# A change to a kernel

A Trainium2 kernel in raw Bass. Each change is traced through the code before it is run; then its result is given, and at the end why.

## The inputs

From the reference program:

~~~python
kernel_name = 'mk_seq_postln_d1_jaxref_r4_a786d5'
_drawn_inputs = setup_inputs
def setup_inputs(seed: int=0):
    np.random.seed(seed)
    _w = jnp.asarray
    def _L0_attn_setup():
        import jax, jax.numpy as jnp
        import numpy as np
        B, N, E, H = (2, 512, 256, 16)
        D = E // H
        LN_EPS = 1e-05
        key = jax.random.key(seed)
        k1, k2 = jax.random.split(key)
        x = jax.random.normal(k1, (B, N, E), dtype=jnp.float32)
        gamma = jnp.ones((E,), dtype=jnp.float32)
        beta = jnp.zeros((E,), dtype=jnp.float32)
        w_qkv = jax.random.normal(k2, (3 * E, E), dtype=jnp.float32) * E ** (-0.5)
        return {'x': x, 'gamma': gamma, 'beta': beta, 'w_qkv': w_qkv}
    _L0_attn_in = _L0_attn_setup()
    def _L0_ffn_setup():
        import jax, jax.numpy as jnp
        import numpy as np
        D_IN, D_HID = (256, 1024)
        def _ternary(key, shape):
            return jax.random.randint(key, shape, -1, 2).astype(jnp.float32)
        def _tlin(x, w, s):
            return jnp.einsum('bsi,oi->bso', x, w) * s
        key = jax.random.key(seed)
        ks = jax.random.split(key, 12)
        inv = lambda fan: 1.0 / np.sqrt(fan).astype(np.float32)
        return {'x': jax.random.normal(ks[0], (4, 512, D_IN), dtype=jnp.float32), 'w1_w': _ternary(ks[1], (D_HID, D_IN)), 'w1_s': jax.random.uniform(ks[2], (D_HID,), dtype=jnp.float32) * inv(D_IN), 'w2_w': _ternary(ks[3], (D_HID, D_IN)), 'w2_s': jax.random.uniform(ks[4], (D_HID,), dtype=jnp.float32) * inv(D_IN), 'h1_w': _ternary(ks[5], (D_HID, D_HID)), 'h1_s': jax.random.uniform(ks[6], (D_HID,), dtype=jnp.float32) * inv(D_HID), 'h2_w': _ternary(ks[7], (D_HID, D_HID)), 'h2_s': jax.random.uniform(ks[8], (D_HID,), dtype=jnp.float32) * inv(D_HID), 'w3_w': _ternary(ks[9], (D_IN, D_HID)), 'w3_s': jax.random.uniform(ks[10], (D_IN,), dtype=jnp.float32) * inv(D_HID)}
    _L0_ffn_in = _L0_ffn_setup()
    _d = {'L0_attn_x': _L0_attn_in['x'], 'L0_attn_gamma': _L0_attn_in['gamma'], 'L0_attn_beta': _L0_attn_in['beta'], 'L0_attn_w_qkv': _L0_attn_in['w_qkv'], 'L0_ffn_w1_w': _L0_ffn_in['w1_w'], 'L0_ffn_w1_s': _L0_ffn_in['w1_s'], 'L0_ffn_w2_w': _L0_ffn_in['w2_w'], 'L0_ffn_w2_s': _L0_ffn_in['w2_s'], 'L0_ffn_h1_w': _L0_ffn_in['h1_w'], 'L0_ffn_h1_s': _L0_ffn_in['h1_s'], 'L0_ffn_h2_w': _L0_ffn_in['h2_w'], 'L0_ffn_h2_s': _L0_ffn_in['h2_s'], 'L0_ffn_w3_w': _L0_ffn_in['w3_w'], 'L0_ffn_w3_s': _L0_ffn_in['w3_s']}
    _x0 = _d['L0_attn_x']
    _d['L0_attn_x'] = jax.random.normal(jax.random.fold_in(jax.random.key(seed), 1), (1, 4096, 256), dtype=_x0.dtype)
    del _x0
    return _d
def setup_inputs(seed=0):
    import zlib
    import numpy as np
    out = dict(_drawn_inputs(seed))
    spreads = {'L0_attn_gamma': (1.0, 0.2), 'L0_attn_beta': (0.0, 0.1)}
    factors = {'L0_ffn_w1_w': 8.0,
     'L0_ffn_w1_s': 8.0,
     'L0_ffn_w2_w': 8.0,
     'L0_ffn_w2_s': 8.0,
     'L0_ffn_h1_w': 8.0,
     'L0_ffn_h1_s': 8.0,
     'L0_ffn_h2_w': 8.0,
     'L0_ffn_h2_s': 8.0,
     'L0_ffn_w3_w': 8.0,
     'L0_ffn_w3_s': 8.0}
    for name, (base, spread) in spreads.items():
        noise = np.random.default_rng([zlib.crc32(name.encode()), seed]).standard_normal(out[name].shape)
        drawn = base * np.exp(spread * noise) if base else spread * noise
        out[name] = jnp.asarray(drawn.astype(out[name].dtype))
    for name, factor in factors.items():
        out[name] = (out[name] * factor).astype(out[name].dtype)
    return out
~~~

## The kernel

This version passes the check below. Parts that the changes do not touch are left out, as marked.

~~~python
import math
import concourse.bass as bass
from concourse import mybir
from contextlib import ExitStack
fp32 = mybir.dt.float32
fp32r = mybir.dt.float32r
bf16 = mybir.dt.bfloat16
int32 = mybir.dt.int32
ALU = mybir.AluOpType
ACT = mybir.ActivationFunctionType
AX = mybir.AxisListType
S, E, H, FF = 4096, 256, 16, 1024
D = E // H
P = 128
# ... lines 15 to 17 left out
TI = QB // P
G, GH = 4, 4
GE = GH * D
NB = G * NJ
VH = 2 * GH
# ... lines 23 to 27 left out
VW = D + 1
# ... lines 29 to 33 left out
NX = 6
# ... lines 35 to 39 left out
LENGTHS = {"qk": (1900, 1100), "v": (1900, 500), "maxT": (600, 500), "acc": (600, 400), "direct": (1750, 1200)}
DEVIATIONS = ((0, 1), (1, 3), (3, NJ))
WARM = 5
INTRO_UNITS = 6
# ... lines 44 to 48 left out
COPIED = ("norm", "qk", "v", "maxT", "acc", "acc_copy")
INTRO_QK = 2
# ... lines 51 to 56 left out
    on = t - TI * (B % NJ)
# ... lines 58 to 70 left out
class Schedule:
    def __init__(self):
# ... lines 73 to 77 left out
        after, turns, last = {}, {}, {}
        for B in range(INTRO_QK + 1, NB):
            first = next(s for s, items in enumerate(per_step) if any(b == B for b, _ in items))
            ahead, s = 0.0, first
# ... lines 82 to 85 left out
            assert s < first
# ... lines 87 to 90 left out
        for B in range(1, NB):
            turns.setdefault(START[B] - MAX_AHEAD + 1, []).append(("maxT", B))
            if B // NJ % 2 == 0:
                after.setdefault(START[B] - MAX_AHEAD, []).append(("v", v_unit(B)))
            last.setdefault(START[B] - MAX_AHEAD, []).append(("neg", B))
# ... lines 96 to 100 left out
        for s, (B, t) in enumerate(STEPS):
            self.ops += [("score", s, 0), ("score", s, 1)]
            units = []
            for item in per_step[s]:
                units.append(("unit",) + item)
                if item[1] == len(maxima_of(item[0])) - 1:
                    units.append(("rowmax", item[0]))
# ... lines 108 to 117 left out
        self.ops += [("x1_turn",), ("av", len(STEPS) - 2), ("av", len(STEPS) - 1), ("acc_copy", NB - 1),
                     ("first", 0), ("acc", NB - 1), ("out", NB - 1)]
        self.ops += [("first", n) for n in range(1, FIRST)]
# ... lines 121 to 123 left out
        self.relay, after = {}, False
# ... lines 125 to 141 left out
        return (1, 0) if (B, n) in self.relay else (0, 1)
    def take_banks(self):
# ... lines 144 to 146 left out
        def take(use):
            nonlocal now
            kept = {("acc", NB - 1): FIRST, ("x1_turn", 0): 2, ("x1_turn", 1): 2}.get(use, 0)
            n = use[1] if use[0] == "first" else min(range(kept, NRING), key=lambda n: back[n])
# ... lines 151 to 157 left out
        for op in self.ops:
# ... lines 159 to 187 left out
            if op[0] == "first":
# ... lines 189 to 198 left out
    def intro(self):
        ops = self.ops
        first = [("unit", 0, n) for n in range(len(maxima_of(0)))]
        second = [("unit", 1, n) for n in range(INTRO_UNITS)]
        half = len(first) // 2
# ... lines 204 to 206 left out
        ops += first[:half] + [("direct", 1, 0)] + first[half:] + [("rowmax", 0), ("neg", 0)]
        ops += [("stat", c) for c in range(4, NJ)] + [("direct", 1, 1), ("norm", 2), ("direct", 1, 2), ("maxT", 0),
                ("direct", 1, 3), ("qk", 2), ("v", 0)] + second + [("inverse", 2)]
# ... lines 210 to 239 left out
    def count(self):
        self.bank, self.former = self.take_banks()
        self.order = {kind: [op[1] for op in self.ops if op[0] == kind] for kind in ("qk", "v", "maxT", "acc", "norm")}
        for kind in ("qk", "v", "maxT", "acc"):
            first = INTRO_QK if kind == "qk" else 0
            assert self.order[kind] == list(range(first, NU if kind == "v" else NB)), kind
PLAN = Schedule()
def block_kernel(nc, x, gamma, beta, wqk, wv, w1, s1, w2, s2, h1w, h1s, h2w, h2s, w3, s3, out):
    with ExitStack() as ctx:
        def sb(name, shape, dt=fp32):
            return ctx.enter_context(nc.sbuf_tensor(name, shape, dt))
# ... lines 251 to 255 left out
        early = [part.rearrange("p s a q -> p (s a q)").rearrange("p (c f) -> p c f", c=w.shape[0] // P)
                 for part, w in ((KB[:, 0:2, :, :], w1), (KB[:, 2:4, :, :], w2), (QX[:, 0:2, :, :], w3))]
# ... lines 258 to 281 left out
def attend(nc, x, gamma, beta, wqk, wv, xres, ident, eps, KB, QX, banks, ff_weights, low_bits, early, x1T, x1_mean,
           x1_rstd, ff_scales, scales, w3_scale, first_done):
    with ExitStack() as ctx:
        def sem(name):
            return ctx.enter_context(nc.semaphore(name))
        def sb(name, shape, dt=fp32):
            return ctx.enter_context(nc.sbuf_tensor(name, shape, dt))
        xnT = sb("xnT", [P, EC, S])
        xn_one = sb("xn", [P, TI, E])
        KA = sb("KA", [P, NKA, 2, QB], fp32r)
        QA = sb("QA", [P, NQA, 2, QB], fp32r)
        MR = sb("MR", [P, NM, QB], bf16)
        ones = sb("ones", [P, 2, P], bf16)
        V = sb("V", [P, NV * TI, VH, VW])
        PR = sb("PR", [P, NPB, GH, QB])
        wg = sb("wg", [P, 2, EC, 2 * GE])
        wvg = sb("wvg", [P, G // 2, EC, 2 * GE])
        qk_hi = sb("qk_hi", [P, QB], fp32r)
        qk_lo = sb("qk_lo", [P, QB], fp32r)
        qk_sb = sb("qk_sb", [P, QB])
        acc_sb = sb("acc_sb", [P, QB])
        mx_sb = sb("mx_sb", [P, NRB, QB])
        pm = sb("pm", [P, 2, TI, 2, 2, NJ])
        rowmax = sb("rowmax", [P, NX, TI, 2, 2])
        mneg = sb("mneg", [P, TI, P], bf16)
        mrest = sb("mrest", [P, TI, 2, 2])
        ident_r = sb("ident_r", [P, P], bf16)
        row_of = sb("row_of", [P, 2, P], bf16)
        mask_of = sb("mask_of", [P, 2, P], bf16)
# ... lines 311 to 317 stand in the diff
        sign = sb("sign", [P, 2])
        table = sb("table", [P, 1])
        picked = sb("picked", [P, 2])
        gb = sb("gb", [P, 2, EC])
        stats = sb("stats", [P, TI, 6])
        mv = sb("mv", [P, NJ, TI, 2])
        std = sb("std", [P, NJ, TI, 1])
        rstd = sb("rstd", [P, NJ, TI, 1])
        low_part = sb("low_part", [P, 1])
        low_max = sb("low_max", [P, 1], int32)
        xn_two = PR[:, NPB - 1, :, :].rearrange("p h q -> p (h q)").rearrange("p (c i e) -> p c i e", c=2, i=TI)
        w_rows = PR[:, 0, 0:2, :].rearrange("p h q -> p (h q)").rearrange("p (x y c f) -> p x y c f", x=2, y=2, c=EC)
        direct_buffers = ((qk_hi, qk_sb), (qk_lo, acc_sb))
        chunks = [xnT[:, 0, WC * slot:WC * (slot + 1)].bitcast(int32) for slot in range(2)]
        low_row = below[0:1, 0:P]
        ored = xnT[:, 1, 0:WC].bitcast(int32)
# ... lines 334 to 338 left out
        consts = sem("consts")
        picked_done = sem("picked_done")
        ones_done = sem("ones_done")
# ... lines 342 to 350 left out
        stat_done = sem("stat_done")
        std_done = sem("std_done")
        rstd_done = sem("rstd_done")
        xn_done = sem("xn_done")
        xnt_ready = sem("xnt_ready")
        xnt_done = sem("xnt_done")
        qk_ready = sem("qk_ready")
        hi_done = sem("hi_done")
        qk_copied = sem("qk_copied")
        lo_done = sem("lo_done")
        hi_stacked = sem("hi_stacked")
        lo_stacked = sem("lo_stacked")
        v_ready = sem("v_ready")
        v_done = sem("v_done")
        mx_ready = sem("mx_ready")
        mx_done = sem("mx_done")
        rowmax_done = sem("rowmax_done")
        mx_copied = sem("mx_copied")
        mneg_part = sem("mneg_part")
        mneg_done = sem("mneg_done")
        mt_ready = sem("mt_ready")
        mrow_done = sem("mrow_done")
        st_ready = sem("st_ready")
        exp_done = sem("exp_done")
        cut_done = sem("cut_done")
        av_done = sem("av_done")
# ... lines 377 to 383 stand in the diff
        x1_stat = sem("x1_stat")
        x1_root = sem("x1_root")
        x1_done = sem("x1_done")
        x1t_ready = sem("x1t_ready")
        x1t_hi = sem("x1t_hi")
        x1t_lo = sem("x1t_lo")
        chunk_load = [sem(f"chunk_load{i}") for i in range(2)]
        or_done = sem("or_done")
        row_load = sem("row_load")
        scale_load = sem("scale_load")
        def k_slot(B):
            n = B % NK
            return KA[:, n, :, :] if n < NKA else KB[:, n - NKA, :, :]
        def q_slot(B):
            n = B % NQ
# ... lines 399 to 405 left out
        def ring_bank(*use):
            return banks[PLAN.bank[use]]
        def st_count(s, h):
            return GH * s + h + 1
# ... lines 410 to 419 left out
        for B, t in STEPS:
# ... lines 421 to 429 left out
        def _(sp):
            def stack(B):
                if B >= NQ:
                    sp.wait_ge(st_ready, st_count(START[B - NQ + 1] - 1, GH - 1))
                if B >= NK:
                    last = B - NK - (B - NK) % NJ + NJ - 1
                    t = min(TI * ((B - NK) % NJ) + TI, steps_of(last)) - 1
                    sp.wait_ge(st_ready, st_count(START[last] + t, GH - 1))
# ... lines 438 to 443 left out
            def fill(B, a, part, q_rows, k_rows, done):
                for to, at, stacked_rows in ((q_slot(B), 0, q_rows), (k_slot(B), GE, k_rows)):
                    for r in stacked_rows:
                        lo = HALF * a + D * r
                        sp.dma_start(to[lo:lo + D, :, :].rearrange("d p q -> d (p q)").bitcast(fp32),
                                     part[at + 2 * D * a:at + 2 * D * (a + 1), :].bitcast(fp32)).then_inc(done, 16)
# ... lines 450 to 477 left out
            sp.dma_start(w3_scale[:, :], ff_scales[4].rearrange("(o e) -> o e", o=1).broadcast_to([P, E]))\
# ... lines 479 to 489 left out
            sp.wait_ge(hi_stacked, stack_count(NB - 1))
            sp.wait_ge(lo_stacked, stack_count(NB - 1))
            for g in range(2, G):
                sp.wait_ge(wg_load[g], 16)
        @block.gpsimd
        def _(pool):
            pool.memset(ident[:, :], 0.0).then_inc(zeroed, 1)
            pool.memset(below[:, :], 0.0).then_inc(zeroed, 1)
            pool.memset(qscale[:, :], float(D) ** -0.5).then_inc(zeroed, 1)
            pool.memset(eps[:, :], EPS).then_inc(consts, 1)
            pool.wait_ge(zeroed, 3)
            pool.affine_select(out=ident[:, :], in_=ident[:, :], compare_op=ALU.not_equal, fill=1.0, base=0,
                               pattern=[[-1, P]], channel_multiplier=1).then_inc(consts, 1)
            pool.affine_select(out=below[:, :], in_=below[:, :], compare_op=ALU.is_ge, fill=MASK, base=QB - P,
                               pattern=[[-1, QB]], channel_multiplier=1).then_inc(consts, 1)
            pool.affine_select(out=qscale[:, :], in_=qscale[:, :], compare_op=ALU.is_gt, fill=1.0, base=GE,
                               pattern=[[0, 1]], channel_multiplier=-1).then_inc(consts, 1)
            pool.memset(V[:, :, :, D:VW], 1.0).then_inc(consts, 1)
            pool.memset(mneg[:, :, :], 0.0).then_inc(consts, 1)
            def split(B):
                pool.wait_ge(qk_copied, qk_count(B))
                if B > INTRO_QK:
                    pool.wait_ge(lo_stacked, stack_count(B - 1))
                pool.tensor_tensor(qk_lo[:, :], qk_sb[:, :], qk_hi[:, :].bitcast(fp32), ALU.subtract)\
                    .then_inc(lo_done, 1)
            def normalise(c):
                pool.wait_ge(rstd_done, 3)
                pool.wait_ge(xnt_ready, EC * c)
                for i in range(TI):
                    pool.tensor_scalar(xn_of(c)[:, i, :], xres[:, TI * c + i, :], mv[:, c, i, 0:1],
                                       rstd[:, c, i, :], ALU.subtract, ALU.mult).then_inc(xn_done, 1)
            def direct(B, k):
                p, side = divmod(k, 2)
                n = 4 * B + k
                hi, whole = direct_buffers[n % 2]
                pool.wait_ge(direct_copied, 2 * (n + 1))
                slot = (q_slot(B), k_slot(B))[side]
                pool.tensor_tensor(slot[:, p, :], whole[:, :], hi[:, :].bitcast(fp32), ALU.add).then_inc(direct_done, 1)
            def cut(s):
                off, n = offset(*STEPS[s]), len(parts(*STEPS[s]))
                pool.wait_ge(exp_done, st_count(s, GH - 1))
# ... lines 531 to 541 stand in the diff
                pool.tensor_tensor(own, own, attn, ALU.add)\
                    .then_inc(res_done, 1)
            for op in PLAN.ops:
                if op[0] == "qk":
                    split(op[1])
                if op[0] == "direct":
# ... lines 548 to 553 stand in the diff
                    B, t = STEPS[op[1]]
                    if t >= TI * (B % NJ):
                        cut(op[1])
                    if (B, t) == (NB - 1, 0):
                        for dst, w, loaded in early:
                            pool.dma_start(dst, w.rearrange("(c p) f -> p c f", p=P)).then_inc(loaded, 16)
            for dst, w, loaded in early:
                pool.wait_ge(loaded, 16)
        @block.scalar
        def _(act):
            def deviation(n):
                first, last = DEVIATIONS[n]
                act.wait_ge(stat_done, 2 * TI * last)
                act.activation(std[:, first:last, :, :], mv[:, first:last, :, 1:2], ACT.Sqrt, bias=eps[:, :])\
                   .then_inc(std_done, 1)
                if n == len(DEVIATIONS) - 1:
                    act.activation(table[:, :], eps[:, :], ACT.Exp).then_inc(tabled, 1)
            def direct(B, k):
# ... lines 572 to 577 left out
                act.activation(hi[:, :], ring_bank("direct", B, k)[:, :], ACT.Copy, scale=sign[:, side:side + 1])\
                   .then_inc(direct_copied, 1)
                act.activation(whole[:, :], ring_bank("direct", B, k)[:, :], ACT.Copy, scale=pick[:, side:side + 1])\
                   .then_inc(direct_copied, 1)
            def copy_xnt(c):
                for f in range(EC):
                    act.wait_ge(xnt_ready, EC * c + f + 1)
                    act.activation(xnT[:, f, QB * c:QB * (c + 1)], ring_bank("norm", c, f)[:, :], ACT.Identity,
                                   scale=gb[:, 0, f:f + 1], bias=gb[:, 1, f:f + 1]).then_inc(xnt_done, 1)
            def high_part(B):
# ... lines 588 to 593 left out
                act.activation(qk_hi[:, :], ring_bank("qk", B)[:, :], ACT.Copy,
                               scale=qscale[:, :]).then_inc(hi_done, 1)
                act.activation(qk_sb[:, :], ring_bank("qk", B)[:, :], ACT.Copy, scale=qscale[:, :])\
                   .then_inc(qk_copied, 1)
            def copy_v(u):
# ... lines 599 to 602 left out
                act.activation(V[:, TI * (u % NV):TI * (u % NV + 1), :, 0:D],
                               ring_bank("v", u)[:, :].rearrange("p (i h d) -> p i h d", i=TI, h=VH),
                               ACT.Copy).then_inc(v_done, 1)
            def relay(B, n):
# ... lines 607 to 610 left out
                act.activation(mx_sb[:, k % NRB, :], ring_bank("unit", B, n, 0)[:, :], ACT.Copy).then_inc(mx_copied, 1)
            def copy_max(B):
                act.wait_ge(mt_ready, B + 1)
                if B >= NM:
                    act.wait_ge(st_ready, st_count(START[B - NM + 1] - 1, GH - 1))
                act.activation(MR[:, B % NM, :], ring_bank("maxT", B)[:, :], ACT.Copy).then_inc(mrow_done, 1)
            def exponent(s, p):
# ... lines 618 to 621 left out
                for h in (2 * p, 2 * p + 1):
                    act.wait_ge(st_ready, st_count(s, h))
                    act.activation(PR[:, s % NPB, h, off:QB], ring_bank("score", s, h)[:, off:QB],
# ... lines 625 to 632 left out
            def copy_sums(B):
# ... lines 634 to 636 left out
                turned = ring_bank("acc", B)[:, :].rearrange("p (i h w) -> p i h w", i=TI, h=GH)
                act.activation(sums[:, :, :, :], turned[:, :, :, 0:VW], ACT.Copy).then_inc(sums_done, 1)
            act.wait_ge(consts, 1)
# ... lines 640 to 642 left out
            for side in range(2):
                for c in range(EC):
                    once = wg[:, 0, c, GE * side:GE * (side + 1)].rearrange("e (a d p o) -> e p a o d", a=2, p=2, o=1)
                    for p in range(2):
                        act.activation(w_rows[:, side, p, c, :].rearrange("e (a r d) -> e a r d", a=2, r=4),
                                       once[:, p, :, :, :].broadcast_to([P, 2, 4, D]), ACT.Copy).then_inc(rows_set, 1)
            act.wait_ge(const_load, 32)
            act.wait_ge(consts, 6)
            act.wait_ge(rows_done, 6)
            for op in PLAN.ops:
# ... lines 653 to 662 left out
                if op[0] == "maxT":
# ... lines 664 to 674 left out
        def _(dve):
# ... lines 676 to 684 left out
            def inverse(n):
                first, last = DEVIATIONS[n]
                dve.wait_ge(std_done, n + 1)
                dve.reciprocal(rstd[:, first:last, :, :], std[:, first:last, :, :]).then_inc(rstd_done, 1)
            def normalise(c):
                dve.wait_ge(rstd_done, 1 if c == 0 else 2)
                for i in range(TI):
                    dve.tensor_scalar(xn_of(c)[:, i, :], xres[:, TI * c + i, :], mv[:, c, i, 0:1],
                                      rstd[:, c, i, :], ALU.subtract, ALU.mult).then_inc(xn_done, 1)
            def maximum(B, n):
                i, c, p = maxima_of(B)[n]
                if n == 0 and B >= 2:
                    dve.wait_ge(rowmax_done, B - 1)
                for a in PLAN.heads(B, n):
                    if PLAN.relayed(B, n, a):
                        k = PLAN.relay[B, n]
                        dve.wait_ge(mx_copied, k + 1)
                        dve.reduce_max(pm[:, B % 2, i, a, p, c:c + 1], mx_sb[:, k % NRB, :], AX.X).then_inc(mx_done, 1)
                        continue
                    bank = ring_bank("unit", B, n, a)
                    dve.wait_ge(mx_ready, 2 * PLAN.index[B, n] + a + 1)
                    dve.reduce_max(pm[:, B % 2, i, a, p, c:c + 1], bank[:, 0:max_width(B, i, c)], AX.X).then_inc(mx_done, 1)
            def row_maximum(B):
                last = len(maxima_of(B)) - 1
                dve.wait_ge(mx_done, max(mx_count(B, last, a) for a in range(2)))
                if B >= NX:
# ... lines 711 to 733 stand in the diff
                    dve.bn_stats(stats[:, i, :], xres[:, i, :]).then_inc(x1_stat, 1)
                dve.wait_ge(x1_stat, TI)
                for i in range(TI):
                    dve.bn_aggr(x1_mean[:, i, :], stats[:, i, :]).then_inc(x1_stat, 1)
            def x1_inverse():
                value, turn = std[:, 0, :, :], std[:, 1, :, :]
                dve.wait_ge(x1_stat, 2 * TI)
                dve.tensor_scalar(value, x1_mean[:, :, 1:2], EPS, None, ALU.add).then_inc(x1_root, 1)
                dve.wait_ge(x1_root, 1)
                dve.tensor_scalar(turn.bitcast(int32), value.bitcast(int32), 1, None, ALU.logical_shift_right)\
                   .then_inc(x1_root, 1)
                dve.wait_ge(x1_root, 2)
                dve.tensor_scalar(x1_rstd[:, :, :].bitcast(int32), turn.bitcast(int32), -1.0, ROOT_BITS,
                                  ALU.mult, ALU.add).then_inc(x1_root, 1)
                for n in range(NEWTON):
                    dve.wait_ge(x1_root, 3 * n + 3)
                    dve.scalar_tensor_tensor(out=turn, in0=x1_rstd[:, :, :], scalar=-0.5, in1=x1_rstd[:, :, :],
                                             op0=ALU.mult, op1=ALU.mult).then_inc(x1_root, 1)
                    dve.wait_ge(x1_root, 3 * n + 4)
                    dve.tensor_tensor(turn, turn, value, ALU.mult).then_inc(x1_root, 1)
                    dve.wait_ge(x1_root, 3 * n + 5)
                    dve.scalar_tensor_tensor(out=x1_rstd[:, :, :], in0=turn, scalar=1.5, in1=x1_rstd[:, :, :],
                                             op0=ALU.add, op1=ALU.mult).then_inc(x1_root, 1)
            def x1_normalise():
                dve.wait_ge(x1_root, 3 * NEWTON + 3)
                for i in range(TI):
                    dve.tensor_scalar(xn_one[:, i, :], xres[:, i, :], x1_mean[:, i, 0:1], x1_rstd[:, i, :],
                                      ALU.subtract, ALU.mult).then_inc(x1_done, 1)
            def x1T_parts():
                dve.wait_ge(st_ready, st_count(START[NB - 2] - 1, GH - 1))
                for f in range(EC):
                    dve.wait_ge(x1t_ready, f + 1)
                    dve.tensor_copy(x1T[:, 0, f, :], ring_bank("x1_turn", f)[:, :]).then_inc(x1t_hi, 1)
                    dve.wait_ge(x1t_hi, f + 1)
                    dve.tensor_tensor(x1T[:, 1, f, :], ring_bank("x1_turn", f)[:, :], x1T[:, 0, f, :].bitcast(fp32),
                                      ALU.subtract).then_inc(x1t_lo, 1)
# ... lines 770 to 776 left out
                dve.wait_ge(or_done, n_chunks - 1)
                dve.tensor_scalar(ored, ored, 2 ** LOW_BITS - 1, None, ALU.bitwise_and).then_inc(or_done, 1)
                dve.wait_ge(or_done, n_chunks)
                dve.tensor_reduce(low_max[:, :], ored, axis=AX.X, op=ALU.max).then_inc(or_done, 1)
                dve.wait_ge(or_done, n_chunks + 1)
                dve.tensor_copy(low_part[:, :], low_max[:, :]).then_inc(or_done, 1)
                dve.wait_ge(row_load, 16)
                dve.tensor_reduce(low_bits[:, :], low_row[:, :], axis=AX.X, op=ALU.max).then_inc(or_done, 1)
                dve.wait_ge(or_done, n_chunks + 3)
            def constants():
                dve.memset(ACC[:, :], 0.0).then_inc(acc_zero, 1)
                dve.wait_ge(consts, 2)
                dve.tensor_copy(ident_r[:, :], ident[:, :]).then_inc(ones_done, 1)
                pairs = ident[:, :].rearrange("q (a y p s) -> q p y a s", a=2, p=2, s=4)
                for p in range(2):
                    dve.tensor_reduce(picked[:, p:p + 1], pairs[:, p, 0, :, :], axis=AX.XY, op=ALU.max)\
                       .then_inc(picked_done, 1)
                for p in range(2):
                    dve.wait_ge(picked_done, p + 1)
                    dve.tensor_copy(ones[:, p, :], picked[:, p:p + 1].broadcast_to([P, P])).then_inc(ones_done, 1)
                dve.memset(row_of[:, :, :], 0.0).then_inc(mask_done, 1)
                dve.memset(mask_of[:, :, :], MASK).then_inc(mask_done, 1)
                dve.tensor_reduce(upper[:, :], ident[:, HALF:P], axis=AX.X, op=ALU.max).then_inc(mask_done, 1)
                dve.wait_ge(mask_done, 3)
                dve.wait_ge(consts, 3)
                for half in range(2):
                    own = slice(HALF * half, HALF * (half + 1))
                    dve.tensor_tensor(row_of[:, half, own], ident[:, 0:HALF], ident[:, HALF:P], ALU.add)\
                       .then_inc(mask_done, 1)
                    dve.scalar_tensor_tensor(out=mask_of[:, half, own], in0=below[:, QB - HALF:QB], scalar=upper[:, :],
                                             in1=below[:, QB - P:QB - HALF], op0=ALU.mult, op1=ALU.add)\
                       .then_inc(mask_done, 1)
                by_16 = ident[:, :].rearrange("q (a y d) -> q y a d", y=2, d=D)
                by_32 = ident[:, :].rearrange("q (a y d) -> q y a d", y=2, d=2 * D)
                for side, lows in ((0, by_16), (1, by_32)):
                    dve.tensor_reduce(low_rows[:, side:side + 1], lows[:, 1, :, :], axis=AX.XY, op=ALU.max)\
                       .then_inc(rows_done, 1)
                for side, scale in ((0, float(D) ** -0.5), (1, 1.0)):
                    dve.wait_ge(rows_done, side + 1)
                    dve.tensor_scalar(pick[:, side:side + 1], low_rows[:, side:side + 1], scale, None, ALU.mult)\
                       .then_inc(rows_done, 1)
                    dve.tensor_scalar(sign[:, side:side + 1], low_rows[:, side:side + 1], -2.0 * scale, scale, ALU.mult,
                                      ALU.add).then_inc(rows_done, 1)
            constants()
            dve.wait_ge(consts, 6)
            for op in PLAN.ops:
                if op[0] == "stat":
                    statistics(op[1])
                if op[0] == "inverse":
                    inverse(op[1])
                if op[0] == "scale" and op[1] <= 2:
                    normalise(op[1])
                if op[0] == "unit":
# ... lines 830 to 839 stand in the diff
                    x1_statistics()
                    x1_inverse()
                    x1_normalise()
                if op[0] == "x1_turn":
                    x1T_parts()
        @block.tensor
        def _(pe):
            def ring_free(*use):
                former = PLAN.former[use]
                if former is None:
                    return
                if former[0] == "score":
                    pe.wait_ge(exp_done, st_count(former[1], former[2]))
                if former[0] == "unit":
                    if PLAN.relayed(*former[1:]):
                        pe.wait_ge(mx_copied, PLAN.relay[former[1:3]] + 1)
# ... lines 856 to 865 left out
                if former[0] == "maxT":
                    pe.wait_ge(mrow_done, former[1] + 1)
                if former[0] == "acc":
                    pe.wait_ge(sums_done, former[1] + 1)
                if former[0] == "x1_turn":
                    pe.wait_ge(x1t_lo, former[1] + 1)
            def warm():
                pe.wait_ge(consts, 3)
                for _ in range(WARM):
                    pe.matmul(ring_bank("norm", 0, 0)[:, :], ident[:, :], below[:, :], start=True, stop=True)
            def transpose_xn(c):
                pe.wait_ge(xn_done, TI * (c + 1))
                for f in range(EC):
                    ring_free("norm", c, f)
                    for i in range(TI):
                        last = pe.transpose(ring_bank("norm", c, f)[:, P * i:P * (i + 1)],
                                            xn_of(c)[:, i, P * f:P * (f + 1)], ident[:, :])
                    last.then_inc(xnt_ready, 1)
            def project_qk(B):
# ... lines 885 to 890 left out
                for c in range(EC):
                    last = pe.matmul(ring_bank("qk", B)[:, :], wg[:, g % 2, c, :], xnT[:, c, QB * j:QB * (j + 1)],
                                     start=(c == 0), stop=(c == EC - 1))
                last.then_inc(qk_ready, 1)
            def project_direct(B, k):
# ... lines 896 to 898 left out
                for c in range(EC):
                    last = pe.matmul(ring_bank("direct", B, k)[:, :], w_rows[:, side, p, c, :],
                                     xnT[:, c, QB * B:QB * (B + 1)], start=(c == 0), stop=(c == EC - 1))
                last.then_inc(direct_ready, 1)
            def project_v(u):
# ... lines 904 to 911 left out
                for i in range(TI):
                    at = QB * j + P * i
                    for c in range(EC):
                        last = pe.matmul(ring_bank("v", u)[:, 2 * GE * i:2 * GE * (i + 1)], xnT[:, c, at:at + P],
                                         wvg[:, pair, c, :], start=(c == 0), stop=(c == EC - 1))
                last.then_inc(v_ready, 1)
            def maximum(B, n):
# ... lines 919 to 926 left out
                if (B, n) == (0, 0):
                    pe.wait_ge(mask_done, 7)
                for a in range(2):
                    ring_free("unit", B, n, a)
                    last = pe.matmul(ring_bank("unit", B, n, a)[:, 0:width], q_slot(B)[rows(a), p, P * i:P * (i + 1)],
                                     k_slot(chunk_block(B, c))[rows(a), p, 0:width], start=True, stop=not diagonal)
                    if not diagonal:
                        last.then_inc(mx_ready, 1)
                if diagonal:
                    for half in range(2):
                        for a in range(2):
                            last = pe.matmul(ring_bank("unit", B, n, a)[:, P * i + HALF * half:P * (i + 1)],
                                             row_of[rows(a), half, :], mask_of[rows(a), half, HALF * half:P],
                                             start=False, stop=(half == 1))
                            if half == 1:
                                last.then_inc(mx_ready, 1)
            def transpose_max(B):
                ring_free("maxT", B)
                pe.wait_ge(mneg_done, B + 1)
                for i in range(TI):
                    last = pe.matmul(ring_bank("maxT", B)[:, P * i:P * (i + 1)], mneg[:, i, :], ident_r[:, :],
                                     start=True, stop=True)
                last.then_inc(mt_ready, 1)
            def score(s, p):
                B, t = STEPS[s]
                if t == 0 and p == 0:
                    pe.wait_ge(mrow_done, B + 1)
                for n, (tile, q, at) in enumerate(parts(B, t)):
                    for a in range(2):
                        h = 2 * p + a
                        if n == 0:
                            ring_free("score", s, h)
                        pe.matmul(ring_bank("score", s, h)[:, at:at + QB - q], ones[rows(a), p, :],
                                  MR[rows(a), B % NM, q:QB], start=True, stop=False)
                    keys = slice(P * (tile % TI), P * (tile % TI + 1))
                    for a in range(2):
                        h = 2 * p + a
                        done = pe.matmul(ring_bank("score", s, h)[:, at:at + QB - q],
                                         k_slot(chunk_block(B, tile // TI))[rows(a), p, keys],
# ... lines 966 to 968 left out
            def product(s):
# ... lines 970 to 974 left out
                pe.wait_ge(exp_done, st_count(s, GH - 1))
                if CUTS[s + 1] > CUTS[s]:
                    pe.wait_ge(cut_done, CUTS[s + 1])
                for tile, q, at in parts(B, t):
                    for h in range(GH):
                        last = pe.matmul(ACC[32 * h:32 * h + VW, q:QB],
                                         V[:, v_tile(B, tile), GH * (B // NJ % 2) + h, :],
                                         PR[:, s % NPB, h, at:at + QB - q], start=(t == 0), stop=(t == steps_of(B) - 1))
                last.then_inc(av_done, 1)
            def transpose_x1():
                pe.wait_ge(x1_done, TI)
                for f in range(EC):
                    ring_free("x1_turn", f)
                    for i in range(TI):
                        last = pe.transpose(ring_bank("x1_turn", f)[:, P * i:P * (i + 1)],
                                            xn_one[:, i, P * f:P * (f + 1)], ident[:, :])
                    last.then_inc(x1t_ready, 1)
            def first_unit(n):
# ... lines 993 to 996 left out
                for c in range(EC):
                    if n == 0:
                        pe.wait_ge(x1t_lo, c + 1)
                    if c == 0:
                        ring_free("first", n)
                    for part in range(2):
                        last = pe.matmul(ring_bank("first", n)[:, :], w[:, c, P * o:P * (o + 1)], x1T[:, part, c, :],
                                         start=(c == 0 and part == 0), stop=(c == EC - 1 and part == 1))
                last.then_inc(first_done, 1)
            def transpose_acc(B):
                ring_free("acc", B)
                pe.wait_ge(acc_done, B + 1)
                for i in range(TI):
                    last = pe.transpose(ring_bank("acc", B)[:, P * i:P * (i + 1)], acc_sb[:, P * i:P * (i + 1)],
                                        ident[:, :])
                last.then_inc(at_ready, 1)
            pe.wait_ge(consts, 2)
            pe.wait_ge(ones_done, 3)
            pe.wait_ge(acc_zero, 1)
            for op in PLAN.ops:
# ... lines 1017 to 1030 left out
                if op[0] == "maxT":
# ... lines 1032 to 1040 left out
                if op[0] == "first":
                    first_unit(op[1])
def feed_forward_exact(nc, h1w, h2w, out, xres, ident, eps, banks, x1T, early, early_load, x1_mean, x1_rstd0,
                       s_sb, s3_sb, first_done):
    with ExitStack() as ctx:
        def sem(name):
            return ctx.enter_context(nc.semaphore("e_" + name))
        def sb(name, shape, dt=fp32):
            return ctx.enter_context(nc.sbuf_tensor("e_" + name, shape, dt))
# ... lines 1050 to 1099 left out
        def program():
# ... lines 1101 to 1178 left out
            def _(dve):
# ... lines 1180 to 1187 left out
                def x1_normalise(T):
                    dve.wait_ge(x1_std, T)
                    dve.reciprocal(rstd[:, :, :], std[:, :, :]).then_inc(x1_rstd, 1)
                    dve.wait_ge(x1_rstd, T)
                    for i in range(TI):
                        own = tokens(T)[i]
                        dve.tensor_scalar(own, own, mv[:, i, 0:1], rstd[:, i, :],
                                          ALU.subtract, ALU.mult).then_inc(x1_kept, 1)
# ... lines 1196 to 1200 left out
                def x1T_low(T):
                    for f in range(EC):
                        dve.wait_ge(x1t_hi, EC * (T - 1) + f + 1)
                        dve.tensor_tensor(x1T[:, 1, f, :], x1_rows[:, f, :], x1T[:, 0, f, :].bitcast(fp32), ALU.subtract)\
                           .then_inc(x1t_lo, 1)
                def low_part(u, buffer, c):
                    dve.wait_ge(hi_done, u + 1)
                    dve.tensor_tensor(hid[:, buffer, 1, c, :], tmp[:, u % NTMP, :],
                                      hid[:, buffer, 0, c, :].bitcast(fp32), ALU.subtract).then_inc(parts_done, 1)
                def y_read(T):
                    if T > 0:
                        dve.wait_ge(stored, 16 * T)
                    for i in range(TI):
                        dve.wait_ge(y_ready, TI * T + i + 1)
                        dve.tensor_tensor(y[:, i, :], RING[2 + i][:, 0:E], s3_sb[:, :], ALU.mult).then_inc(y_done, 1)
# ... lines 1216 to 1226 left out
                def y_normalise(T):
                    dve.wait_ge(y_std, T + 1)
                    dve.reciprocal(yrstd[:, :, :], ystd[:, :, :]).then_inc(y_rstd, 1)
                    dve.wait_ge(y_rstd, T + 1)
                    for i in range(TI):
                        last = dve.tensor_scalar(y[:, i, :], y[:, i, :], ymv[:, i, 0:1], yrstd[:, i, :],
                                                 ALU.subtract, ALU.mult)
                    last.then_inc(o_done, 1)
                def keep_first():
                    for i in range(TI):
                        own = tokens(0)[i]
                        dve.tensor_scalar(own, own, x1_mean[:, i, 0:1], x1_rstd0[:, i, :], ALU.subtract, ALU.mult)\
                           .then_inc(x1_kept, 1)
                def y_last(i):
                    T = NB - 1
                    dve.wait_ge(y_ready, TI * T + i + 1)
                    dve.tensor_tensor(y[:, i, :], RING[2 + i][:, 0:E], s3_sb[:, :], ALU.mult).then_inc(y_done, 1)
# ... lines 1244 to 1250 left out
                def normalise_last(i):
                    dve.wait_ge(y_std, NB + i)
                    dve.reciprocal(yrstd[:, i, :], ystd[:, i, :]).then_inc(y_rstd, 1)
                    dve.wait_ge(y_rstd, NB + i)
                    dve.tensor_scalar(y[:, i, :], y[:, i, :], ymv[:, i, 0:1], yrstd[:, i, :],
                                      ALU.subtract, ALU.mult).then_inc(o_done, 1)
                for T in range(NB):
                    if T > 0:
                        y_read(T - 1)
                    for o in range(FC):
                        u = unit(T, o)
                        dve.wait_ge(silu_done, FC * T + o + 1)
                        dve.scalar_tensor_tensor(out=tmp[:, u % NTMP, :], in0=RING[2 * (o % 3) + 1][:, :],
                                                 scalar=s_sb[:, 1, o:o + 1], in1=tmp[:, u % NTMP, :],
                                                 op0=ALU.mult, op1=ALU.mult).then_inc(glu_done, 1)
# ... lines 1266 to 1293 left out
            def _(pe):
                for loaded in early_load:
                    pe.wait_ge(loaded, 16)
                for T in range(NB):
                    for o in range(FIRST // 2 if T == 0 else 0, FC):
# ... lines 1299 to 1302 left out
                        for w, at in ((w1_sb, 0), (w2_sb, 1)):
                            for c in range(EC):
                                if T > 0 and o == 0 and at == 0:
                                    pe.wait_ge(x1t_lo, EC * (T - 1) + c + 1)
                                for part in range(2):
                                    last = pe.matmul(RING[2 * (o % 3) + at][:, :], w[:, c, P * o:P * (o + 1)],
                                                     x1T[:, part, c, :], start=(c == 0 and part == 0),
                                                     stop=(c == EC - 1 and part == 1))
                        last.then_inc(glu_ready, 1)
                    for n in range(2 * FC):
# ... lines 1313 to 1320 left out
                        for c in range(FC):
                            if o == 0:
                                pe.wait_ge(parts_done, unit(T, FC * layer) + c + 1)
                            for part in range(2):
                                last = pe.matmul(RING[(4 + n) % NR][:, :], w[:, c, P * o:P * (o + 1)],
                                                 hid[:, (T + layer) % 2, part, c, :], start=(c == 0 and part == 0),
                                                 stop=(c == FC - 1 and part == 1))
# ... lines 1328 to 1332 left out
                    for i, c in order:
                        if i == 0:
                            pe.wait_ge(parts_done, unit(T, 2 * FC) + c + 1)
                        for part in range(2):
                            last = pe.matmul(RING[2 + i][:, 0:E], hid[:, T % 2, part, c, P * i:P * (i + 1)],
                                             w3_sb[:, c, :], start=(c == 0 and part == 0),
                                             stop=(c == FC - 1 and part == 1))
# ... lines 1340 to 1344 left out
def feed_forward(nc, w1, s1, w2, s2, h1w, h1s, h2w, h2s, w3, s3, out, xres, ident, eps, banks):
    with ExitStack() as ctx:
        sems = []
        def sem(name, kept=False):
            s = ctx.enter_context(nc.semaphore(name))
            if not kept:
                sems.append(s)
            return s
        def sb(name, shape, dt=fp32):
            return ctx.enter_context(nc.sbuf_tensor(name, shape, dt))
# ... lines 1355 to 1399 left out
        def program(b):
# ... lines 1401 to 1444 left out
            def _(dve):
                def layernorm_x1(T):
# ... lines 1447 to 1454 left out
                    dve.reciprocal(rstd[:, :, :], std[:, :, :]).then_inc(x1_rstd, 1)
                    dve.wait_ge(x1_rstd, T + 1)
                    for i in range(TI):
                        dve.tensor_scalar(x1[:, T, i, :], tok[i], mv[:, i, 0:1], rstd[:, i, :],
                                          ALU.subtract, ALU.mult).then_inc(x1_done, 1)
                def gated(T):
                    for o in range(FC):
                        n = FC * T + o
                        dve.wait_ge(silu_done, n + 1)
                        dve.scalar_tensor_tensor(out=hid[:, 0, o, :], in0=RING[2 * (o % 3) + 1][:, :],
                                                 scalar=s_sb[:, 1, o:o + 1], in1=gate[:, n % 2, :],
                                                 op0=ALU.mult, op1=ALU.mult).then_inc(glu_done, 1)
                def residual(T):
                    for i in range(TI):
                        dve.wait_ge(y_ready, TI * T + i + 1)
                        dve.tensor_tensor(y[:, T, i, :], RING[2 + i][:, 0:E], s3_sb[:, :], ALU.mult).then_inc(y_done, 1)
# ... lines 1471 to 1479 left out
                def output(T):
                    dve.wait_ge(y_std, T + 1)
                    dve.reciprocal(yrstd[:, :, :], ystd[:, :, :]).then_inc(y_rstd, 1)
                    dve.wait_ge(y_rstd, T + 1)
                    for i in range(TI):
                        last = dve.tensor_scalar(o_sb[:, T, i, :], y[:, T, i, :], ymv[:, i, 0:1], yrstd[:, i, :],
                                                 ALU.subtract, ALU.mult)
# ... lines 1487 to 1541 left out
        with ExitStack() as ctx_l:
            block = ctx_l.enter_context(nc.Block())
            @block.sync
            def _(sp):
                for v, s in enumerate((s1, s2, h1s, h2s)):
                    sp.dma_start(s_sb[:, v, :], s).then_inc(s_load, 16)
                sp.dma_start(s3_sb[:, :], s3.rearrange("(o e) -> o e", o=1).broadcast_to([P, E])).then_inc(s_load, 16)
# ... lines 1549 to 1559 left out
def kernel(**inputs):
# ... lines 1561 to 1564 left out
    w = _np.asarray(inputs["L0_attn_w_qkv"]).reshape(3, G, 2, 2, D, EC, P)
# ... lines 1566 to 1591 left out
~~~

## The check

Each version is built for the chip and then run in the instruction-level simulator with its race detector on. The run must end, and the outputs must be finite and agree with the reference within bounds. A version can fail by a data race, a semaphore race, a deadlock, NaN or inf, wrong values, a read of memory that it has not written, or a refusal by the build. The simulator fills memory that was never written with NaN and refuses most reads of bytes that still belong to an earlier tile.

## Change 1, to the kernel above

~~~diff
--- before.py
+++ after.py
@@ -311,7 +311,6 @@
         upper = sb("upper", [P, 1])
         below = sb("below", [P, QB])
         sums = sb("sums", [P, TI, GH, VW])
-        recip = sb("recip", [P, TI, GH, 1])
         qscale = sb("qscale", [P, 1])
         low_rows = sb("low_rows", [P, 2])
         pick = sb("pick", [P, 2])
@@ -377,7 +376,6 @@
         acc_done = sem("acc_done")
         at_ready = sem("at_ready")
         sums_done = sem("sums_done")
-        recip_done = sem("recip_done")
         attn_done = sem("attn_done")
         res_done = sem("res_done")
         first_chunk = sem("first_chunk")
@@ -531,11 +529,25 @@
                 corners = PR[:, s % NPB, :, off:off + n * P].rearrange("k h (n q) -> k h n q", n=n)
                 pool.affine_select(out=corners, in_=corners, compare_op=ALU.is_ge, fill=0.0, base=0,
                                    pattern=[[0, GH], [0, n], [1, P]], channel_multiplier=-1).then_inc(cut_done, 1)
+            def negate_maximum(B):
+                pool.wait_ge(rowmax_done, B + 1)
+                if B >= 1:
+                    pool.wait_ge(mt_ready, B)
+                column = mneg[:, :, :].rearrange("q i (a y p s) -> q i a y p s", a=2, p=2, s=4)
+                first, second, third = (column[:, :, :, 0, :, part] for part in range(3))
+                pool.tensor_scalar(first, rowmax[:, B % NX, :, :, :], -1.0, None, ALU.mult).then_inc(mneg_part, 1)
+                pool.wait_ge(mneg_part, 3 * B + 1)
+                pool.scalar_tensor_tensor(out=mrest[:, :, :, :], in0=rowmax[:, B % NX, :, :, :], scalar=-1.0,
+                                         in1=first, op0=ALU.mult, op1=ALU.subtract).then_inc(mneg_part, 1)
+                pool.wait_ge(mneg_part, 3 * B + 2)
+                pool.tensor_copy(second, mrest[:, :, :, :]).then_inc(mneg_part, 1)
+                pool.wait_ge(mneg_part, 3 * B + 3)
+                pool.tensor_tensor(third, mrest[:, :, :, :], second, ALU.subtract).then_inc(mneg_done, 1)
             def attention_out(B):
                 g, j = divmod(B, NJ)
-                pool.wait_ge(recip_done, B + 1)
+                pool.wait_ge(sums_done, B + 1)
                 attn = sums[:, :, :, 0:D]
-                pool.tensor_tensor(attn, attn, recip[:, :, :, :].broadcast_to([P, TI, GH, D]), ALU.mult)\
+                pool.tensor_tensor(attn, attn, sums[:, :, :, D:VW].broadcast_to([P, TI, GH, D]), ALU.divide)\
                     .then_inc(attn_done, 1)
                 pool.wait_ge(attn_done, B + 1)
                 own = xres[:, TI * j:TI * (j + 1), GE * g:GE * (g + 1)].rearrange("p i (h d) -> p i h d", h=GH)
@@ -548,6 +560,8 @@
                     direct(op[1], op[2])
                 if op[0] == "scale" and op[1] > 2:
                     normalise(op[1])
+                if op[0] == "neg":
+                    negate_maximum(op[1])
                 if op[0] == "out":
                     attention_out(op[1])
                 if op[0] == "score" and op[2] == 1:
@@ -711,23 +725,6 @@
                     dve.wait_ge(mneg_done, B - NX + 1)
                 dve.tensor_reduce(rowmax[:, B % NX, :, :, :], pm[:, B % 2, :, :, :, 0:B % NJ + 1], axis=AX.X, op=ALU.max)\
                    .then_inc(rowmax_done, 1)
-            def negate_maximum(B):
-                dve.wait_ge(rowmax_done, B + 1)
-                if B >= 1:
-                    dve.wait_ge(mt_ready, B)
-                column = mneg[:, :, :].rearrange("q i (a y p s) -> q i a y p s", a=2, p=2, s=4)
-                first, second, third = (column[:, :, :, 0, :, part] for part in range(3))
-                dve.tensor_scalar(first, rowmax[:, B % NX, :, :, :], -1.0, None, ALU.mult).then_inc(mneg_part, 1)
-                dve.wait_ge(mneg_part, 3 * B + 1)
-                dve.scalar_tensor_tensor(out=mrest[:, :, :, :], in0=rowmax[:, B % NX, :, :, :], scalar=-1.0,
-                                         in1=first, op0=ALU.mult, op1=ALU.subtract).then_inc(mneg_part, 1)
-                dve.wait_ge(mneg_part, 3 * B + 2)
-                dve.tensor_copy(second, mrest[:, :, :, :]).then_inc(mneg_part, 1)
-                dve.wait_ge(mneg_part, 3 * B + 3)
-                dve.tensor_tensor(third, mrest[:, :, :, :], second, ALU.subtract).then_inc(mneg_done, 1)
-            def invert_sums(B):
-                dve.wait_ge(sums_done, B + 1)
-                dve.reciprocal(recip[:, :, :, :], sums[:, :, :, D:VW]).then_inc(recip_done, 1)
             def x1_statistics():
                 dve.wait_ge(res_done, NB - NJ + 1)
                 for i in range(TI):
@@ -830,10 +827,6 @@
                     maximum(op[1], op[2])
                 if op[0] == "rowmax":
                     row_maximum(op[1])
-                if op[0] == "neg":
-                    negate_maximum(op[1])
-                if op[0] == "out":
-                    invert_sums(op[1])
                 if op[0] == "test":
                     test_weights()
                 if op[0] == "x1":
~~~

### Trace

1. Hunks in order.
   - `recip` (SBUF) and the semaphore `recip_done` go.
   - `negate_maximum` appears on Pool. It reads `rowmax`, writes `mneg` and `mrest`, waits on `rowmax_done`, `mt_ready` and `mneg_part`, and raises `mneg_part` and `mneg_done`.
   - `attention_out` waits on `sums_done` and divides `sums[..., 0:D]` by `sums[..., D:VW]`.
   - The Pool loop handles `neg`.
   - DVE loses `negate_maximum` and `invert_sums`, and its loop loses the `neg` and `out` branches.

2. Names. `recip` was used only in `invert_sums` and `attention_out`, and both uses are gone from the printed code. Space only shrinks. `mneg`, `mrest`, `rowmax` and `mneg_part` are still allocated.

3. Operands. All new Pool operands lie in SBUF: `mneg` bf16, `mrest`, `rowmax` and `sums` fp32. GpSimd cannot reach PSUM, and none of these is PSUM. `column` splits 128 as a=2, y=8, p=2, s=4, so `first` has i step 128, a step 64, p step 4. This is the same pattern DVE took, with all partitions in dim 0. Pool already runs `tensor_scalar` and `tensor_tensor` here. `scalar_tensor_tensor` and `ALU.divide` are new to Pool. The Trainium skill does not say whether Pool takes these two forms, so this stays a residual build risk, not a finding.

4. First write of `mneg`. Is the Pool `memset(mneg)` ordered before neg(0)'s write? Pool itself never waits for `consts` 6, and Pool queue order alone is not relied on. neg(0) waits for `rowmax_done` 1. DVE raises that in its op loop, after `dve.wait_ge(consts, 6)`. The six `consts` increments are eps, three selects, V and `mneg`, so 6 means all have landed. The memset is therefore complete before neg(0) writes.

5. Chain inside neg, B=0. `first` raises `mneg_part` to 1 and the wait is 1. The second instruction makes 2, wait 2. The copy makes 3, wait 3. The last raises `mneg_done` to 1. For B=1, the waits are 4, 5, 6. For B=31, they are 94, 95, 96. Only three increments per B go to `mneg_part`, and each is waited for before the next is issued. No other increment can meet the wait.

6. Reuse of `mneg` and `mrest` at B=1. `pool.wait_ge(mt_ready, 1)` needs PE's maxT(0), whose matmuls read `mneg` and which itself waits for `mneg_done` 1. The last Pool instruction of B=0, which reads `mrest` and `second`, is complete by then. At B=31 `mt_ready` 31 does the same. WAR and WAW are both ordered.

7. `rowmax` now crosses engines. NX=6. Pool reads slot B%6 after `rowmax_done` B+1. That value needs DVE's reductions 0..B, raised once each. At B=6 DVE rewrites slot 0. The kept line is `dve.wait_ge(mneg_done, B - NX + 1)`, value 1, which follows neg(0)'s reads. At B=31 it waits for 26, so neg(25) is done with slot 1. The slot is held long enough.

8. Divide. `sums_done` B+1 comes from ACT's copy of all VW=17 columns, so the denominators at column 16 and the numerators at 0..15 are both written. The output covers only 0:D and the divisor column is untouched, so the in-place write cannot damage its broadcast input. Values: `recip` times numerator becomes a direct quotient, a rounding difference. A row sum contains the ones column and the positive exponentials, so a zero divisor is no more likely than before the change. The next Pool instruction still waits for `attn_done` B+1.

9. Can ACT overwrite `sums` for B+1 too early, now that no DVE step sits there? Lines 634 to 636 are left out. The residual add reads `sums` and raises `res_done`; in both versions it is the last reader, on Pool. The divisor read ends at `attn_done`, before that add is issued. Whatever protects the add therefore protects the divisor too.

10. Waits lost with the DVE blocks: `rowmax_done`, `mt_ready`, own `mneg_part`, `sums_done`. Which later DVE writes leaned on them? `maximum` waits for `rowmax_done` B-1 before reusing `pm`. `x1_statistics` waits for `res_done` 25, which covers B=24, the last group's j=0 addition. `x1T_parts` waits for `st_ready` and `x1t_ready`. `x1_inverse` rewrites `std`, whose readers were earlier DVE reciprocals, and `res_done` 25 lies far past the normalising that used them. `test_weights` writes `ored` in `xnT`; its opening lines and the SP loads are left out, so a lost indirect order there cannot be settled, but its chunks are gated by their own load semaphores.

11. Deadlock: does Pool reach neg(B) with something ahead that needs it? In the intro, `("rowmax", 0), ("neg", 0)` stand before `("maxT", 0)`. DVE can produce rowmax(0) from PE units without neg. Ahead of neg(0), Pool has constants, `direct(1, 0)` and earlier items fed by ACT copies at the same places in the list. In steady state neg(B) is listed from `START[B] - MAX_AHEAD`, and maxT(B) one step later. Pool's `cut(s)` waits for exponentials of a score already listed, and score(B) needs maxT(B), listed after neg(B).

12. A sharper candidate: `split(B)` waits for `lo_stacked` of B-1, and SP's `stack` waits for `st_ready` of older blocks. If those scores stood after qk(B), Pool would hold neg behind the split. ACT must also keep `qk_hi` until its stacking DMA ends, through left-out lines, and ACT's `copy_max` follows in the same list. A loop through maxT would therefore catch ACT in the passing order too. The printed lines give no cycle unique to Pool.

13. DVE waiting for Pool: rowmax(B) needs neg(B-6). neg(B-6) was ahead of it on DVE's own queue in the same list, so it is ahead in list order now. `attention_out(B)` needs the ACT copy for `acc`, which comes before `out` in the printed tail `("acc", NB - 1), ("out", NB - 1)`. No wait points forward.

14. Weighing. Riskiest new access: Pool's read of `rowmax[:, B % NX]` against DVE's rewrite, closed by `dve.wait_ge(mneg_done, B - NX + 1)`. What remains is the build's acceptance of the two Pool operations and unseen orderings around `test_weights`. A pass is the forecast, with a refusal by the build as the likeliest alternative.

Verdict before the run: it passes the check (chance of passing: 80 in 100).

### Result

The version was refused by the build.

~~~text
ValueError: I-720: Engine Pool is invalid for TensorScalarPtr instruction. Must be DVE. A scalar_tensor_tensor runs only on the Vector engine (DVE), and the compiler refuses the program. Use nc.vector.scalar_tensor_tensor
  line 267, in block_kernel: attend(nc, x, gamma, beta, wqk, wv, xres, ident, eps, KB, QX, banks, (w1, w2, h1w, h2w, w3), low_bits,
  line 492, in attend: @block.gpsimd
  line 564, in _: negate_maximum(op[1])
  line 540, in negate_maximum: pool.scalar_tensor_tensor(out=mrest[:, :, :, :], in0=rowmax[:, B % NX, :, :, :], scalar=-1.0,
~~~

## Trying a fix

The message refuses `pool.scalar_tensor_tensor(out=mrest[:, :, :, :], ...)` in `negate_maximum`: engine Pool is invalid for a TensorScalarPtr instruction, which only DVE takes. The change moved the function from DVE to Pool and kept this form; step 3 of the trace had left it as a risk. No other printed Pool line uses it. The instruction computes `rowmax * -1.0 - first`. A repair on Pool has to supply the same value from forms that Pool already runs: a `tensor_scalar` that writes the negated maximum to `mrest`, then a `tensor_tensor` that subtracts `first` in place. The second must wait for both results, so each B raises `mneg_part` four times and the waits become 4B+2, 4B+3 and 4B+4. Returning the line to DVE would split the moved chain.

~~~diff
--- before.py
+++ after.py
@@ -537,10 +537,11 @@
                 first, second, third = (column[:, :, :, 0, :, part] for part in range(3))
                 pool.tensor_scalar(first, rowmax[:, B % NX, :, :, :], -1.0, None, ALU.mult).then_inc(mneg_part, 1)
-                pool.wait_ge(mneg_part, 3 * B + 1)
-                pool.scalar_tensor_tensor(out=mrest[:, :, :, :], in0=rowmax[:, B % NX, :, :, :], scalar=-1.0,
-                                         in1=first, op0=ALU.mult, op1=ALU.subtract).then_inc(mneg_part, 1)
-                pool.wait_ge(mneg_part, 3 * B + 2)
+                pool.tensor_scalar(mrest[:, :, :, :], rowmax[:, B % NX, :, :, :], -1.0, None, ALU.mult)\
+                    .then_inc(mneg_part, 1)
+                pool.wait_ge(mneg_part, 4 * B + 2)
+                pool.tensor_tensor(mrest[:, :, :, :], mrest[:, :, :, :], first, ALU.subtract).then_inc(mneg_part, 1)
+                pool.wait_ge(mneg_part, 4 * B + 3)
                 pool.tensor_copy(second, mrest[:, :, :, :]).then_inc(mneg_part, 1)
-                pool.wait_ge(mneg_part, 3 * B + 3)
+                pool.wait_ge(mneg_part, 4 * B + 4)
                 pool.tensor_tensor(third, mrest[:, :, :, :], second, ALU.subtract).then_inc(mneg_done, 1)
             def attention_out(B):
~~~

Both replacement forms already run on Pool, and negation is exact, so `mrest` keeps its value. At B=0 the waits are 2, 3 and 4, at B=31 they are 126, 127 and 128, each the full count issued so far. `mt_ready` still guards the reuse of `mneg` and `mrest`. The main risk is a fault that the refusal hid: `ALU.divide` in Pool's `tensor_tensor`, or an order lost around left-out DVE lines. A pass remains likelier. Chance of passing: 72 in 100.

The patched version was refused by the build.

~~~text
AssertionError: tensor_tensor on nc.gpsimd: divide with in0 dt.float32, in1 dt.float32 and out dt.float32 has no Pool-engine datapath: with a floating-point out the Pool engine runs only pow, or add, subtract and mult on floating-point inputs (neuron-cc: NCC_IBIR766 "the Pool engine only supports pow/add/subtract/mult for float TensorTensor", or NCC_IXCG966 / NCC_IXCG083 when in0 is a 32- or 64-bit integer); use nc.vector.tensor_tensor
  line 267, in block_kernel: attend(nc, x, gamma, beta, wqk, wv, xres, ident, eps, KB, QX, banks, (w1, w2, h1w, h2w, w3), low_bits,
  line 492, in attend: @block.gpsimd
  line 567, in _: attention_out(op[1])
  line 551, in attention_out: pool.tensor_tensor(attn, attn, sums[:, :, :, D:VW].broadcast_to([P, TI, GH, D]), ALU.divide)\
~~~

### A second try, on top of the first

The run shows that the first fault is gone and that another, which it hid, now shows. The build has passed `negate_maximum` and stops in `attention_out`: Pool's `tensor_tensor` has no fp32 divide, only pow, add, subtract and mult. The change set this off when it replaced the product with `recip` by `ALU.divide` and dropped DVE's reciprocal. No other printed Pool line divides. A repair has to supply reciprocals before Pool's multiply, and a completion count that Pool waits for. DVE has `reciprocal`; it can write over the denominator column `sums[:, :, :, D:VW]`, so the tile `recip` stays removed and `negate_maximum` stays on Pool. Only the semaphore, the DVE branch at `out` and the mult have to return. Building reciprocals from Pool's pow would rest on an accuracy that nothing printed settles.

~~~diff
--- before.py
+++ after.py
@@ -377,4 +377,5 @@
         at_ready = sem("at_ready")
         sums_done = sem("sums_done")
+        recip_done = sem("recip_done")
         attn_done = sem("attn_done")
         res_done = sem("res_done")
@@ -547,7 +548,7 @@
             def attention_out(B):
                 g, j = divmod(B, NJ)
-                pool.wait_ge(sums_done, B + 1)
+                pool.wait_ge(recip_done, B + 1)
                 attn = sums[:, :, :, 0:D]
-                pool.tensor_tensor(attn, attn, sums[:, :, :, D:VW].broadcast_to([P, TI, GH, D]), ALU.divide)\
+                pool.tensor_tensor(attn, attn, sums[:, :, :, D:VW].broadcast_to([P, TI, GH, D]), ALU.mult)\
                     .then_inc(attn_done, 1)
                 pool.wait_ge(attn_done, B + 1)
@@ -727,4 +728,7 @@
                 dve.tensor_reduce(rowmax[:, B % NX, :, :, :], pm[:, B % 2, :, :, :, 0:B % NJ + 1], axis=AX.X, op=ALU.max)\
                    .then_inc(rowmax_done, 1)
+            def invert_sums(B):
+                dve.wait_ge(sums_done, B + 1)
+                dve.reciprocal(sums[:, :, :, D:VW], sums[:, :, :, D:VW]).then_inc(recip_done, 1)
             def x1_statistics():
                 dve.wait_ge(res_done, NB - NJ + 1)
@@ -829,4 +833,6 @@
                 if op[0] == "rowmax":
                     row_maximum(op[1])
+                if op[0] == "out":
+                    invert_sums(op[1])
                 if op[0] == "test":
                     test_weights()
~~~

Pool's multiply now uses a form it ran before the change. DVE waits for ACT's `sums_done`, rewrites the column in place, and Pool waits for `recip_done` B+1, so both the numerators and the reciprocals are ordered. ACT's next copy likely waits for `attn_done` or `res_done`, which follow every read of the column. The risk left is that left-out wait, or an order that the move of `negate_maximum` lost; the DVE position in the list is the original one. Chance of passing: 83 in 100.

The patched version passed the check.

The run confirms that the build takes both chains and that the simulator finds no race, no deadlock and no wrong value; it was not run on a chip. The patch cures the fault for the check. It gives up the divide on Pool and brings a DVE reciprocal and `recip_done` back, and Pool issues a fifth instruction per `negate_maximum`. What ACT's copy waits for before it rewrites `sums` was a guess at left-out lines.

## Why change 1 failed

Two rules of the build decide the case, and both go by engine: which instruction form the engine takes, and which ALU operation it takes within a form for the given dtypes. Before the change neither rule was touched. `negate_maximum` ran on DVE, which takes the fused form, and the row sums were inverted by `dve.reciprocal`, so `attention_out` on Pool had only an `ALU.mult` and an `ALU.add` to do. Semaphores, slots and values play no part in either refusal.

On a chip. The build refuses this version, so no program exists and nothing reaches a chip.

The trace in hindsight. Step 3 reached both faults and left them open. It said that `scalar_tensor_tensor` and `ALU.divide` are "new to Pool" and kept them as "a residual build risk, not a finding". Step 14 rightly found the `rowmax` slot reuse closed by `dve.wait_ge(mneg_done, B - NX + 1)`. Its forecast of a pass was wrong, though it named a refusal by the build as the likeliest alternative. The runs bear out both halves of that risk: the second refusal showed once the first was gone.

The printed code gave a hint, though not the rules. Every printed `scalar_tensor_tensor` of the version before the change is on `dve`, and Pool's printed `tensor_tensor` calls there use only subtract, add and mult. The engine rules themselves had to be known.

The work on semaphores in steps 4 to 7 holds: six `consts` increments, `mneg_part` 94 to 96 at B=31, and slot 1 with a wait of 26 for the last `rowmax`. The patched version passed with `negate_maximum` still on Pool, its waits now counting four increments per B.

To carry over. When a block moves from the Vector engine to Pool, check each instruction form, and each ALU operation within it, against what Pool accepts; a `scalar_tensor_tensor` must stay on the Vector engine or be rewritten as plain `tensor_scalar` and `tensor_tensor` steps with their waits recounted. With a floating-point output, Pool's `tensor_tensor` takes only pow, or add, subtract and mult on floating-point inputs, so an fp32 divide there is refused; it can become a reciprocal on the Vector engine and a multiply on Pool.
